# Earlier right-hand sums for the last layer's aggregation, and where they are stored

A Trainium2 kernel in Tile, reviewed for correctness before it was run.

## The reference

~~~python
import numpy as np
import jax
import jax.numpy as jnp
def _softmax(x, axis=-1):
    return jax.nn.softmax(x, axis=axis)
def _gelu(x):
    return jax.nn.gelu(x, approximate=True)
def _silu(x):
    return jax.nn.silu(x)
def _sigmoid(x):
    return jax.nn.sigmoid(x)
def _layernorm(x, axis=-1, eps=1e-5):
    m = jnp.mean(x, axis=axis, keepdims=True)
    v = jnp.var(x, axis=axis, keepdims=True)
    return (x - m) / jnp.sqrt(v + eps)
def _scatter_add(tgt, idx, src, axis=0):
    return tgt.at[idx].add(src)
def _segment_sum(src, seg, n):
    return jax.ops.segment_sum(src, seg, n)
kernel_name = 'mk_adj_resnorm_d2_adj_512_050c91'
def setup_inputs(seed: int = 0):
    np.random.seed(seed)
    _w = jnp.asarray
    def _rec_inputs():
        import jax
        import jax.numpy as jnp
        _gk = jax.random.key(seed)
        x = -0.0002928 + 1 * jax.random.normal(jax.random.fold_in(_gk, 1), (3327, 512), jnp.float32)
        _a = jax.random.bernoulli(jax.random.fold_in(_gk, 2), 0.00961827, (3327, 3327))
        _af = _a.astype(jnp.float32)
        adj = _af
        return x, adj
    x, adj = _rec_inputs()
    def _L0_gnn_setup():
        import jax, jax.numpy as jnp
        import numpy as np
        N = 8192
        D = 512
        L = 2
        NEG_SLOPE = 0.01
        def _gat_layer(x, W, adj):
            proj = x @ W
            Wh, Ws = jnp.split(proj, 2, axis=-1)
            scores = Wh @ Ws.T
            a = jax.nn.softmax(scores, axis=-1) * adj
            out = a @ Wh
            out = out + x
            return jax.nn.leaky_relu(out, NEG_SLOPE)
        key = jax.random.key(seed)
        k1, k2, k3 = jax.random.split(key, 3)
        inputs = jax.random.normal(k1, (N, D), dtype=jnp.float32)
        adj = jax.random.randint(k2, (N, N), 0, 2).astype(jnp.float32)
        W_stack = jax.random.normal(k3, (L, D, 2 * D), dtype=jnp.float32) * (1.0 / np.sqrt(D))
        return {'inputs': inputs, 'adj': adj, 'W_stack': W_stack}
    _L0_gnn_all = _L0_gnn_setup()
    _L0_gnn_in = {k: v for k, v in _L0_gnn_all.items() if k in ('W_stack', )}
    del _L0_gnn_all
    def _L1_gnn_setup():
        import jax, jax.numpy as jnp
        import numpy as np
        def _bin_sign(v):
            return jnp.sign(v)
        def _bin_sign_z(v):
            return jnp.maximum(jnp.sign(v), 0.0)
        key = jax.random.key(seed)
        k1, k2, k3 = jax.random.split(key, 3)
        N, D_IN, D_OUT = (8192, 512, 512)
        x = jax.random.normal(k1, (N, D_IN), dtype=jnp.float32)
        support = jax.random.uniform(k2, (N, N), dtype=jnp.float32)
        weight = jax.random.normal(k3, (D_OUT, D_IN), dtype=jnp.float32)
        return {'x': x, 'support': support, 'weight': weight}
    _L1_gnn_all = _L1_gnn_setup()
    _L1_gnn_in = {k: v for k, v in _L1_gnn_all.items() if k in ('weight', )}
    del _L1_gnn_all
    return {
        "x": x,
        "adj": adj,
        "L0_gnn_W_stack": _L0_gnn_in["W_stack"],
        "L1_gnn_weight": _L1_gnn_in["weight"],
    }
def reference(x, adj, L0_gnn_W_stack, L1_gnn_weight):
    import jax
    import jax.numpy as jnp
    def _L0_gnn_ref(inputs, adj, W_stack):
        import jax, jax.numpy as jnp
        import numpy as np
        N = 8192
        D = 512
        L = 2
        NEG_SLOPE = 0.01
        def _gat_layer(x, W, adj):
            proj = x @ W
            Wh, Ws = jnp.split(proj, 2, axis=-1)
            scores = Wh @ Ws.T
            a = jax.nn.softmax(scores, axis=-1) * adj
            out = a @ Wh
            out = out + x
            return jax.nn.leaky_relu(out, NEG_SLOPE)
        x = inputs
        for l in range(W_stack.shape[0]):
            x = _gat_layer(x, W_stack[l], adj)
        return x
    def _L1_gnn_ref(x, support, weight):
        import jax, jax.numpy as jnp
        import numpy as np
        def _bin_sign(v):
            return jnp.sign(v)
        def _bin_sign_z(v):
            return jnp.maximum(jnp.sign(v), 0.0)
        bw = _bin_sign(weight)
        ba = _bin_sign_z(x)
        xw = ba @ bw.T
        out = support @ xw
        return jax.nn.relu(out)
    x = _layernorm(x + _L0_gnn_ref(x, adj, L0_gnn_W_stack), axis=-1)
    x = _layernorm(x + _L1_gnn_ref(x, adj, L1_gnn_weight), axis=-1)
    return x
_drawn_inputs = setup_inputs
def setup_inputs(seed=0):
    import zlib
    import numpy as np
    out = dict(_drawn_inputs(seed))
    spreads = {}
    factors = {}
    for name, (base, spread) in spreads.items():
        noise = np.random.default_rng([zlib.crc32(name.encode()), seed]).standard_normal(out[name].shape)
        drawn = base * np.exp(spread * noise) if base else spread * noise
        out[name] = jnp.asarray(drawn.astype(out[name].dtype))
    for name, factor in factors.items():
        out[name] = (out[name] * factor).astype(out[name].dtype)
    return out
~~~

## The kernel before

This version passed the check below.

Parts that the change does not touch are left out, as marked.

~~~python
from contextlib import ExitStack
import concourse.bass as bass
import concourse.tile as tile
from concourse import mybir
from concourse.bass import ts
from concourse.masks import make_identity
from concourse._compat import with_exitstack
F32 = mybir.dt.float32
F16 = mybir.dt.float16
F8 = mybir.dt.float8e4
BF16 = mybir.dt.bfloat16
I32 = mybir.dt.int32
AF = mybir.ActivationFunctionType
ALU = mybir.AluOpType
AX = mybir.AxisListType
PSUM = bass.MemoryType.PSUM
P = 128
CT = 4
CW = CT * P
B = 32
HW = CW // 2
NEG_SLOPE = 0.01
EPS = 1e-5
FAR = -1e30
# ... lines 25 to 33 left out
):
    nc = tc.nc
    N, D = x.shape
    L = w_stack.shape[0]
    KD = D // P
    HD = D // 2
    NT = -(-N // P)
    NC = -(-NT // CT)
    NQ = NT // 2
    assert NT % 2 == 0 and D == 4 * P
    def rows(t):
        return min(P, N - t * P)
# ... lines 46 to 53 left out
    keep = ctx.enter_context(tc.tile_pool(name="keep", bufs=1))
    ring = ctx.enter_context(tc.tile_pool(name="ring", bufs=2))
    ops = ctx.enter_context(tc.tile_pool(name="ops", bufs=2))
    small = ctx.enter_context(tc.tile_pool(name="small", bufs=4))
    ps_ch = ctx.enter_context(tc.tile_pool(name="ps_ch", bufs=3, space=PSUM))
    ps_acc = ctx.enter_context(tc.tile_pool(name="ps_acc", bufs=4, space=PSUM))
    ps_tr = ctx.enter_context(tc.tile_pool(name="ps_tr", bufs=1, space=PSUM))
    LOOK = 2 * NQ + 4
    SBUFS = LOOK + 3
    def slot(shape, dtype, name):
        return ring.tile(shape, dtype, tag="s", bufs=SBUFS, name=name)
    ident = keep.tile([P, P], F32, name="ident")
    make_identity(nc, ident)
    ident_h = keep.tile([P, P], BF16, name="ident_h")
    nc.vector.tensor_copy(ident_h, ident)
    eps = keep.tile([P, 1], F32, name="eps")
    nc.vector.memset(eps, EPS)
    mv = keep.tile([P, NT, 2], F32, name="mv")
    nc.vector.memset(mv, 1.0)
    rstd = keep.tile([P, NT], F32, name="rstd")
    cnt = keep.tile([P, NQ * NQ], F16, name="cnt")
    nc.vector.memset(cnt, 0.0)
    pad = P - rows(NT - 1)
    there = keep.tile([P, 2], F32, name="there")
    nc.vector.reduce_sum(there[:, 0:1], ident[:, : P - pad], axis=AX.X)
    nc.vector.tensor_scalar(there[:, 1:2], there[:, 0:1], -1.0, -FAR, ALU.add, ALU.mult)
    wh = [keep.tile([P, 3, HD], F32, name=f"wh{q}") for q in range(NQ)]
    x1_d = tc.dram_tile([N, D], F32, name="x1_d")
    h_d = tc.dram_tile([N, D], F32, name="h_d")
    ba_d = tc.dram_tile([NT, P, D], BF16, name="ba_d")
    xw_d = tc.dram_tile([NT, P, D], F16, name="xw_d")
    adj_d = tc.dram_tile([NQ, P, NQ, 7, P], F8, name="adj_d")
    xs_d = [tc.dram_tile([NQ, P, 8, 2, P], F32, name=f"xs_d{l}") for l in range(L)]
    ws_d = [tc.dram_tile([NQ, P, 4, HD], F32, name=f"ws_d{l}") for l in range(L)]
    gs_d = [tc.dram_tile([NC, P, 7, 2, HW], F32, name=f"gs_d{l}") for l in range(L)]
    def load_rows(eng, dst, src, r):
        cut = r - r % 16
        engines = eng if isinstance(eng, tuple) else (eng,)
        if cut:
            engines[0].dma_start(out=dst[:cut], in_=src[:cut])
# ... lines 94 to 112 left out
    def copy_out(n, dst, src):
        if n % 2:
            nc.scalar.copy(dst, src)
        else:
            nc.vector.tensor_copy(dst, src)
    S1, S2, A11, A12, A21, A22, S3, S4 = range(8)
    B11, B21, B22, T4, T1, T2, T3 = range(7)
    def seven(lane, name, multiply, c11, c12, c21, c22):
        pool, tag = lane
        bank, held = {}, {}
        def product(i, b, start):
            if start:
                bank[b] = pool.tile([P, HW], F32, tag=tag, name=f"p{b}_{name}")
            multiply(i, bank[b], start)
        def copied(i, b):
            if not held:
                two = slot([P, 2, HW], F32, f"h0_{name}"), slot([P, 2, HW], F32, f"h1_{name}")
                held.update(zip(("p1", "p5", "u2", "u3"), (t[:, e] for t in two for e in (0, 1))))
# ... lines 131 to 143 left out
    LEFT = dict(zip(range(1, 8), (A11, A12, S4, A22, S1, S2, S3)))
    RIGHT = dict(zip(range(1, 8), (B11, B21, B22, T4, T1, T2, T3)))
# ... lines 146 to 164 left out
    w_rows, w_laid, wT, m_of, wsum_of, x_first, keys_first = ({} for _ in range(7))
    def turn_x(xT, a, xt):
        nc.vector.transpose(
            xT[:, :, ts(a, P)].rearrange("p k (r v) -> p r k v", v=B),
            xt.rearrange("p r (u k) -> p r k u", u=B),
        )
    def key_sums(l, q, a, xT, between=lambda: None):
# ... lines 172 to 187 left out
    def transpose_w(l, h, k, lane):
        pool, tag = lane
        pt = pool.tile([P, D], F32, tag=tag, name=f"pwT_{l}_{h}_{k}")
# ... lines 191 to 213 left out
    def sums_w(l):
        wsum_of[l] = ops.tile([P, 4, 2, HD], F32, tag="gs", name=f"wsum_{l}")
        def part(k, half):
            lo, hi = w_rows[l, 0, k], w_rows[l, 0, 2 + k]
            b11, b12, b21, b22 = lo[:, :HD], lo[:, HD:], hi[:, :HD], hi[:, HD:]
            t1, t2, t3, t4 = (wsum_of[l][:, i, k] for i in range(4))
            for to, x1, x2 in ((t1, b12, b11), (t2, b22, t1)) if half == 0 else (
                (t3, b22, b12), (t4, b21, t2)
            ):
                nc.vector.tensor_tensor(to, x1, x2, ALU.subtract)
        return [lambda k=k, half=half: part(k, half) for half in range(2) for k in range(2)]
    def product_m(l, lane):
        pm = {}
        def one(d, k):
            if k == 0:
                pool, tag = lane
                pm[d] = pool.tile([P, D], F32, tag=tag, name=f"pm_{l}_{d}")
# ... lines 231 to 236 left out
    def project(l, pre):
        src = x if l == 0 else x1_d
        xTs, rows_of = {}, {}
        def load_x(c):
            rows_of[c] = []
            for t in tiles_of(c):
                some = src[t * P : t * P + rows(t), :]
                if c == 0:
                    xt = slot([P, D], F32, f"xr_{l}_{t}")
                    load_rows(nc.sync, xt, some, rows(t))
                else:
                    xt = slot([P, P // B, P], F32, f"xr_{l}_{t}")
                    if rows(t) < P:
                        nc.gpsimd.memset(xt[:, rows(t) // B :], 0.0)
                    load_laid(nc.sync, xt, some, rows(t))
                rows_of[c].append(xt)
        def transpose_first(lane):
            pool, tag = lane
            xTs[0] = pre.tile([P, KD, CW], F32, tag="xT", bufs=2, name=f"xT_{l}_0")
            pts = [pool.tile([P, CW], F32, tag=tag, name=f"pxt_{l}_{k}") for k in range(KD)]
# ... lines 257 to 262 left out
        def transpose_x(c, a):
            if a == 0:
                xTs[c] = pre.tile([P, KD, CW], F32, tag="xT", bufs=2, name=f"xT_{l}_{c}")
            turn_x(xTs[c], a, rows_of[c][a])
        if l == 0:
            load_x(0)
        else:
            xTs[0] = x_first[l]
        wa = pre.tile([P, KD, D], F32, tag="wa", bufs=1, name=f"wa_{l}")
# ... lines 272 to 278 left out
        if l == 0:
            transpose_first(acc_lane)
        parts = sums_w(l) if l == 0 else []
        wsum = wsum_of[l]
        lo, hi = wa[:, 0:2], wa[:, 2:4]
        wr = {B11: lo[:, :, :HD], B21: hi[:, :, :HD], B22: hi[:, :, HD:]}
        wr.update({i: wsum[:, e] for e, i in enumerate((T1, T2, T3, T4))})
        m = pre.tile([P, KD, D], F32, tag="m", bufs=1, name=f"m_{l}")
        if l == 0:
            m_of[l] = [m[:, 0:2], m[:, 2:4]]
        msum = pre.tile([P, 4, 2, HD], F32, tag="msum", bufs=1, name=f"msum_{l}")
# ... lines 290 to 303 left out
        def project_values(c, a, lane, between=lambda: None):
            q = c * CT // 2 + a
            of = {}
            b12 = slot([P, HD], F32, f"wb12_{l}_{q}")
            b11, b21, b22 = (wh[q][:, i] for i in range(3))
            def multiply(i, bank, start):
                for k in range(2):
                    nc.tensor.matmul(
                        bank, of[LEFT[i]][:, k], wr[RIGHT[i]][:, k],
                        start=(start and k == 0), stop=(k == 1), skip_group_check=True,
                    )
            def done():
# ... lines 316 to 324 left out
        def queries(c, lanes):
            xT = xTs[c]
            gs = {
                i: slot([P, 2, HW], F32, f"gsp_{l}_{c}_{i}")
                for i in (range(7) if len(halves_of(c)) == 2 else (B11, B21))
            }
            def store(*which):
                for i in which:
                    nc.gpsimd.dma_start(out=gs_d[l][c][:, i], in_=gs[i])
            if len(halves_of(c)) == 1:
                def one(e):
                    pg = ps_ch.tile([P, HW], F32, tag="ch", name=f"pg_{l}_{c}_{e}")
                    for k in range(KD):
# ... lines 338 to 340 left out
                        )
                    copy_out(e, gs[B11 if e < 2 else B21][:, e % 2], pg)
                return (
                    None, [lambda e=e: one(e) for e in range(KD)] + [lambda: store(B11, B21)], []
# ... lines 345 to 352 left out
            def multiply(et):
                def go(i, bank, start):
                    for k in range(2):
                        nc.tensor.matmul(
                            bank, ml[LEFT[i]][:, k, ts(et, P)], xr[RIGHT[i]][:, k],
                            start=(start and k == 0), stop=(k == 1), skip_group_check=True,
                        )
                return go
# ... lines 361 to 370 left out
        def sums_m():
            of = left(*m_of[l])
            left_sums(
                *(of[i] for i in (A11, A12, A21, A22, S1, S2, S3, S4)),
                eng=nc.gpsimd if l else nc.vector,
            )
            if l > 0:
# ... lines 378 to 380 left out
        def prepare(c):
            start, *chains[c] = queries(c, (ch_lane, ch_lane if c else acc_lane))
            if start:
                start()
        if l == 0:
            first = project_values(0, 0, ch_lane, lambda: (parts[0](), parts[1]()))
            second = project_values(0, 1, ch_lane)
            first.pop(0)()
            for do in parts[2:]:
                do()
            turns = [lambda k=k: transpose_w(l, 0, k, tr_lane) for k in range(KD)]
            turns += [second.pop(0), lambda: None]
            turns += [lambda k=k: transpose_w(l, 1, k, tr_lane) for k in range(KD)]
            for do in first + second[:2]:
                do()
                turns.pop(0)()
# ... lines 397 to 400 left out
            sums_m()
        else:
            first, second = (
                project_values(0, a, lane) for a, lane in enumerate((ch_lane, acc_lane))
            )
            sums_m()
            weave(first, second, [lambda: prepare(0)])
        for c in range(NC):
            turns = []
# ... lines 410 to 415 left out
            turns = rest + turns
            rest = [chains[c][1].pop()] if chains[c][1] else []
            if c + 2 < NC:
                load_x(c + 2)
            if c == 0:
                weave(*chains[c], turns)
            else:
                one, two = chains[c]
                pairs = pairs_of[c]
# ... lines 425 to 431 left out
    def binary_weight(k, wt):
        neg = ring.tile([P, D], BF16, tag="xr", name=f"neg_w_{k}")
        nc.vector.tensor_scalar(neg, wt, 0.0, None, ALU.is_lt)
        sg = keep.tile([P, D], BF16, name=f"bw_{k}")
        nc.vector.scalar_tensor_tensor(sg, wt, 0.0, neg, ALU.is_gt, ALU.subtract)
        bw.append(sg)
    def attention(l, att):
# ... lines 439 to 443 left out
        WS = 3
        def load_gs(c, i, n=1):
            if i == 0:
                gs[c] = ops.tile([P, 7, 2, HW], F32, tag="gs", bufs=2, name=f"gs_{l}_{c}")
            if i <= (T3 if len(halves_of(c)) == 2 else B21):
                nc.sync.dma_start(out=gs[c][:, i : i + n], in_=gs_d[l][c][:, i : i + n])
        def load_xs(c, q):
            if len(halves_of(c)) == 2:
                groups = (S1, 4), (A22, 3)
            else:
                groups = (A11, 4),
            for i, (a, n) in enumerate(groups):
                t = ops.tile([P, 4 - i, 2, P], F32, tag=f"xs{i}", name=f"xs{i}_{l}_{c}_{q}")
# ... lines 457 to 459 left out
        def product(c, q, bank, a, b, start):
            if start:
                ch[bank] = ps_ch.tile([P, HW], F32, tag="ch", name=f"p{bank}_{l}_{c}_{q}")
            for k in range(2):
                nc.tensor.matmul(
                    ch[bank], xs[c, q, a][:, k], gs[c][:, b, k],
                    start=(start and k == 0), stop=(k == 1), skip_group_check=True,
                )
        def scores(c, q, s):
# ... lines 469 to 474 left out
            def copied(name, bank):
                ch[name] = att.tile([P, HW], F32, tag=name, bufs=1, name=f"{name}_{l}_{c}_{q}")
# ... lines 477 to 506 left out
            def maximum(i):
                t = sc[i, q]
                if q == NQ - 1 and pad:
                    nc.vector.tensor_scalar(
                        t[:, 1], t[:, 1], there[:, 0:1], there[:, 1:2], ALU.mult, ALU.add
                    )
                if q == 1:
                    top[i] = att.tile([P, 2, HW], F32, tag=f"top{i % 2}", bufs=1,
                                      name=f"top_{l}_{i}")
                    nc.vector.tensor_tensor(top[i], sc[i, 0], t, ALU.max)
                elif q > 1:
                    nc.vector.tensor_tensor(top[i], top[i], t, ALU.max)
            if s == 1:
# ... lines 520 to 533 left out
        def column_max(g):
            w = HW // B
            part = small.tile([P, w], F32, tag="mxq", bufs=1, name=f"mxq_{l}_{g}")
            quad = small.tile([P, P // B, w], F32, tag="mx4", bufs=1, name=f"mx4_{l}_{g}")
            whole = small.tile([P, w], F32, tag="mx", bufs=1, name=f"mx_{l}_{g}")
# ... lines 539 to 554 left out
            def back():
                off[g] = att.tile([P, 1, HW], F32, tag=f"off{g % 2}", bufs=1,
# ... lines 557 to 564 left out
        def load_adj(g, q):
            i0, n = half_cols(g)
            at = att.tile([P, 2, HW], F32, tag="adj", bufs=4, name=f"adj_{l}_{g}_{q}")
# ... lines 568 to 593 left out
        def exponential(g, q):
            if q == 0:
                total[g] = att.tile([P, 2, HW], F32, tag="total", name=f"total_{l}_{g}")
# ... lines 597 to 609 left out
        def halved_sums(g, q):
            at = adj[g, q]
            t = adj[g, q, "b"] = att.tile(
# ... lines 613 to 629 left out
        def sums(g, q, s):
            t = att.tile([P, 3, P], F32, tag="as", bufs=3, name=f"as_{l}_{g}_{q}")
# ... lines 632 to 638 left out
        def load_ws(g, q):
            t = att.tile([P, 4, HD], F32, tag="ws", bufs=WS, name=f"ws_{l}_{g}_{q}")
            nc.sync.dma_start(out=t, in_=ws_d[l][q])
            ws[g, q] = t
        def values(g, q):
            sc.pop((g, q))
            a = asum.pop((g, q))
            t = ws.pop((g, q))
            w = wh[q]
            b = w[:, 0], w[:, 1], t[:, 1], t[:, 2], t[:, 0], w[:, 2], t[:, 3]
            if q == 0:
                acc[g] = [
                    ps_acc.tile([P, 2, HD], F32, tag="acc", name=f"acc_{l}_{g}_{i}")
                    for i in range(4)
                ]
            def one(i):
                nc.tensor.matmul(
                    acc[g][i // 2][:, i % 2], a[i], b[i],
                    start=(q == 0 and i % 2 == 0), stop=(q == NQ - 1), skip_group_check=True,
                )
            got = [((i + 0.5) / 7, lambda i=i: one(i)) for i in range(7)]
# ... lines 660 to 665 left out
        def take_out(g, i):
            def s(name):
                out_[name] = att.tile([P, HD], F32, tag=f"o{name}", bufs=1,
                                      name=f"o{name}_{l}_{g}")
                return out_[name]
            if i == 1:
                out_[g] = [
                    ring.tile([P, D], F32, tag="h", name=f"h_{l}_{t}") for t in half_tiles(g)
                ]
            lo, hi = (out_.get(g) or (None, None))
            if i == 1:
                nc.scalar.copy(s("p1"), acc[g][0][:, 0])
                nc.vector.tensor_tensor(lo[:, :HD], acc[g][0][:, 1], out_["p1"], ALU.add)
            elif i == 3:
                nc.vector.tensor_tensor(s("u2"), acc[g][1][:, 0], out_["p1"], ALU.add)
                nc.vector.tensor_tensor(s("u3"), acc[g][1][:, 1], out_["u2"], ALU.add)
            elif i == 5:
                c12 = lo[:, HD:]
                nc.vector.tensor_tensor(c12, acc[g][2][:, 0], out_["u2"], ALU.add)
                nc.vector.tensor_tensor(hi[:, HD:], acc[g][2][:, 0], out_["u3"], ALU.add)
                nc.vector.tensor_tensor(c12, acc[g][2][:, 1], c12, ALU.add)
            elif i == 6:
                nc.vector.tensor_tensor(hi[:, :HD], acc[g][3][:, 0], out_["u3"], ALU.add)
        def finish(g):
            sm = total[g][:, 0]
            nc.gpsimd.tensor_tensor(sm, sm, total[g][:, 1], ALU.add)
            pz = ps_tr.tile([P, 2, P], F32, tag="tr", name=f"pz_{l}_{g}")
            rz = small.tile([P, 2], F32, tag="rz", name=f"rz_{l}_{g}")
# ... lines 694 to 701 left out
            def fetch(i):
                t = mine[i]
                span = slice(t * P, t * P + rows(t))
                for name, src in (("xres", x1_d), ("x0", x)) if last else (("xres", x),):
                    xr = ring.tile([P, D], F32, tag="xr", name=f"{name}_{l}_{t}")
                    load_rows(nc.sync, xr, src[span, :], rows(t))
                    held[i, name] = xr
            def residual(i):
# ... lines 710 to 718 left out
                if last:
                    nc.vector.tensor_tensor(hh[:r], hh[:r], held[i, "x0"][:r], ALU.add)
                load_rows(nc.gpsimd, h_d[span, :] if last else x1_d[span, :], hh, r)
            def sign(i):
                t, hh = mine[i], hs[i]
                r = rows(t)
                st = small.tile([P, 6], F32, tag="bn", name=f"bn_{t}")
                nc.vector.bn_stats(st[:r], hh[:r])
                nc.vector.bn_aggr(mv[:r, t, :], st[:r])
                ba = held[i] = att.tile([P, D], BF16, tag="ba", bufs=1, name=f"ba_{t}")
# ... lines 729 to 731 left out
            def lay(i):
                bt = held[i] = ring.tile([P, P // B, P], BF16, tag="xr", name=f"bt_{mine[i]}")
                load_laid(nc.sync, bt, ba_d[mine[i]], P)
            def turn(i):
                r = rows(mine[i])
                if g < NQ - 2:
                    bt = held[i]
                    held[i] = att.tile([P, KD, P], BF16, tag="baT", bufs=1,
# ... lines 740 to 746 left out
                pt = ps_tr.tile([P, KD, P], BF16, tag="tr", name=f"pbt_{mine[i]}")
                for k in range(KD):
                    nc.tensor.transpose(pt[:, k, :r], by_tile[:r, k], ident_h[:r, :r])
                held[i] = att.tile([P, KD, P], BF16, tag="baT", bufs=1, name=f"baT_{mine[i]}")
                nc.scalar.copy(held[i][:, :, :r], pt[:, :, :r])
            def linear(i):
                t = mine[i]
                r = rows(t)
                pw = ps_tr.tile([P, D], F32, tag="tr", name=f"pxw_{t}")
# ... lines 756 to 759 left out
                if g >= NQ - 2:
                    nc.scalar.copy(xw[t][:r], pw[:r])
                    return
                xh = att.tile([P, D], F16, tag="ba", bufs=1, name=f"xwh_{t}")
                nc.scalar.copy(xh[:r], pw[:r])
                load_rows(nc.gpsimd, xw_d[t], xh, r)
            fetch(0)
            if not last:
                return [norm, lambda: residual(0), lambda: fetch(1), lambda: None,
                        lambda: residual(1)]
            free = [] if g == NQ - 1 else [lambda: None]
            if g < NQ - 2:
                return [
# ... lines 773 to 777 left out
            return [
                *(free if g == NQ - 2 else []), norm, lambda: residual(0), lambda: (sign(0), fetch(1)), *free,
                lambda: turn(0), lambda: linear(0), lambda: residual(1), lambda: sign(1), *free,
                lambda: turn(1), lambda: linear(1),
            ]
        if last:
            wts = {}
            def load_weight(k):
                wts[k] = ring.tile([P, D], F32, tag="h", name=f"wT_{k}")
# ... lines 787 to 790 left out
        else:
            end = len(ahead) - LOOK
            parts = []
            for i in range(2 * KD):
                h, t = divmod(i, KD)
                early[end - 14 + i] = [(0.9, lambda h=h, t=t: load_w_laid(l + 1, h, t))]
                early.setdefault(end - 6 + i, []).append(
                    (0.75, lambda h=h, t=t: turn_w(l + 1, h, t))
                )
            def begin_m():
                m_of[l + 1] = [
                    ops.tile([P, 2, D], F32, tag="xs0", name=f"m{e}_{l + 1}") for e in range(2)
                ]
            early[end + 3] = [(0.9, lambda: load_w(l + 1, 0))]
            n = len(steps) - end - 3
            early[end + 2] = [(0.2, begin_m)]
            for i, do in enumerate(product_m(l + 1, ch_lane)):
                early.setdefault(end + 3 + i * n // (KD * KD), []).append(
                    (0.3 + 0.4 * (i % 2), do)
                )
            early.setdefault(end + 7, []).append((0.6, lambda: parts.extend(sums_w(l + 1))))
            def turn_first(a):
                if a == 0:
                    x_first[l + 1] = ops.tile([P, KD, CW], F32, tag="gs", name=f"xT_{l + 1}_0")
                turn_x(x_first[l + 1], a, laid.pop(0))
            def load_first(a):
                laid.append(slot([P, P // B, P], F32, f"xr_{l + 1}_{a}"))
                load_laid(nc.sync, laid[-1], x1_d[ts(a, P), :], P)
            def keys_of_first(a):
                keys_first[l + 1, a] = key_sums(l + 1, a, a, x_first[l + 1])
            laid, n = [], len(steps)
            for a in range(CT):
                early.setdefault(n - 9 + a, []).append((0.9, lambda a=a: load_first(a)))
                early.setdefault(n - 4 + a // 2, []).append((0.45, lambda a=a: turn_first(a)))
            for a in range(CT // 2):
                early.setdefault(n - 2, []).append((0.6 + a / 10, lambda a=a: keys_of_first(a)))
            for i in range(4):
                early.setdefault(end + 7 + i, []).append((0.65, lambda: parts.pop(0)()))
        first = NQ * (NQ - 3) - 4
        mine = [i for i, e in enumerate(steps) if e[1] % L == l]
        late = [i for i in mine if i >= first][::-1]
        alone = list(range(11 - LOOK, -2, 2))
        room = [i for i, e in enumerate(steps[:first]) if e[1] % L != l and 3 <= e[1] < 10]
        places = alone + [
            room[n * len(room) // (len(late) - len(alone))] for n in range(len(late) - len(alone))
        ]
        blocks = {i: steps[i] for i in mine if i < first}
        blocks.update({i: steps[j] for i, j in zip(places, late)})
        later, after = [], []
        first_products = NQ * NQ - EARLY
        for v in range(-LOOK - 4, len(steps)):
            u = v + LOOK
            if 0 <= v + WS - 1 < len(steps):
                load_ws(*steps[v + WS - 1])
            if 0 <= v + 4 < len(steps):
                load_adj(*steps[v + 4])
            if v + 4 in blocks and (v + 4 < 0 or blocks[v + 4] != steps[v + 4]):
                load_adj(*blocks[v + 4])
            if 0 <= u + 2 < len(ahead):
                c, q, h = ahead[u + 2]
                if h == 0:
                    load_xs(c, q)
            if u == -4:
                load_gs(0, 0, 7)
            c, i = divmod(u - 7, 2 * NQ)
            if 0 <= c < NC - 1 and i % 2 == 0 and i // 2 < 7:
                load_gs(c + 1, i // 2)
            work, after = after, []
            if 0 <= v + 3 < len(steps):
                s3 = steps[v + 3]
                work += [(0.0, lambda: shift(*s3)), (0.12, lambda: exponential(*s3))]
            if 0 <= v + 2 < len(steps):
                s2 = steps[v + 2]
                work += [(0.01, lambda: running(*s2)), (0.4, lambda: masked(*s2))]
            if v + 2 in blocks:
                of = blocks[v + 2]
                work += [
                    (0.6, lambda: halved_sums(*of)), (0.62, lambda: exact(*of)),
                    (0.61, lambda: halved(*of)),
                ]
                after.append((0.5, lambda of=of: keep_blocks(*of)))
            if later:
                work += [(0.7, later.pop(0))]
            if 0 <= u < len(ahead):
                work += scores(*ahead[u])
            if v >= 0:
                work += values(*steps[v])
            work += early.get(v, [])
            if last and 0 <= v - first_products < EARLY:
                p = v - first_products
                work += [(0.5, lambda i=i: aggregate(0, 0, p, i)) for i in BANKS[0]]
            for _, do in sorted(work, key=lambda e: e[0]):
                do()
            if v >= 0 and steps[v][1] == NQ - 1:
                later += finish(steps[v][0])
            if last:
                load_products(v)
        if not last:
            for do in later:
                do()
            return
        fill = [
            (g, b, p, i) for g, b in ((0, 1), (0, 2), (1, 0), (1, 1), (1, 2), (1, 3))
            for p in range(EARLY) for i in BANKS[b]
        ]
        for e, (n, do) in enumerate(zip((4, 16, 44, 8, 10, 12, 12, 8, 7), later)):
            do()
            if e == 6:
                product_sums(EARLY)
            for e in fill[:n]:
                aggregate(*e)
            fill = fill[n:]
        for e in fill:
            aggregate(*e)
        finale(att)
    JL = 2
    NS = -(-NQ // JL)
    EARLY = NQ - 2
    XH = NT // 2
    BANKS = (0, 1), (2, 3), (4, 5), (6,)
    BLOCKS = 0, 1, 4, 5, 3, 6, 2
    xw, xw_tiles, xt, ah, po = {}, [], {}, {}, {}
    def load_products(v):
        first = NQ * (NQ - 3), NQ * NQ - 16
        if v in first:
            xh = ops.tile([P, XH, D], F16, tag="gs", name=f"xw_{len(xw_tiles)}")
            xw_tiles.append(xh)
            for a in range(XH):
                xw[len(xw)] = xh[:, a]
        if v == first[1] and rows(NT - 1) < P:
            nc.gpsimd.memset(xw[NT - 1], 0.0)
        for t in range(2 * NQ - 4):
            g, i = divmod(t, 2)
            made = (g + 1) * NQ - 1 + (7, 13)[i]
            if v == max(made + 3, first[t // XH] + t % XH):
                nc.sync.dma_start(out=xw[t], in_=xw_d[t])
        p = v - NQ * (NQ - 1) - 2
        if 0 <= p < EARLY:
            product_sums(p)
        n = v - NQ * NQ + 3 * NS
        if 0 <= n < 3 * NS:
            load_aggregate(*divmod(n, NS))
    def product_sums(p):
        x1, x2 = xw[2 * p], xw[2 * p + 1]
        xt[p] = wh[p].bitcast(F16).rearrange("p a n -> p (a n)")[:, : 4 * HD].rearrange(
            "p (i n) -> p i n", i=4
        )
        right_sums(x1[:, :HD], x1[:, HD:], x2[:, :HD], x2[:, HD:], *(xt[p][:, i] for i in range(4)))
    def load_aggregate(g, s):
        n = min(JL, NQ - s * JL)
        t = slot([P, JL, 7, P], F8, f"ahl_{g}_{s}")
        nc.sync.dma_start(out=t[:, :n], in_=adj_d[g][:, s * JL : s * JL + n])
        for p in range(n):
            ah[g, s * JL + p] = t[:, p]
    def aggregate(g, b, p, i):
        if p == 0 and (i == BANKS[b][0] or (g, i) == (NQ - 1, 5)):
            pool, tag = (ps_acc, "acc") if g % 2 else (ps_ch, "ch") if b < 3 else (ps_tr, "tr")
            if g == NQ - 1 and i == 5:
                (pool, tag), b = (ps_acc, "acc"), 4
            po[g, b] = pool.tile([P, 2, HD], F32, tag=tag, name=f"agg_{g}_{b}")
        x1, x2, t = xw[2 * p], xw[2 * p + 1], xt.get(p)
        if i < 2:
            of = (x1, x2)[i][:, :HD]
        else:
            of = (t[:, 1], t[:, 2], t[:, 0], x2[:, HD:], t[:, 3])[i - 2]
        own = (g, i) == (NQ - 1, 5)
        nc.tensor.matmul(
            po[g, 4 if own else b][:, i % 2], ah[g, p][:, BLOCKS[i]], of,
            start=(p == 0 and (own or i % 2 == 0)), stop=(p == NQ - 1), skip_group_check=True,
        )
    def finale(att):
        g0 = NQ - 1
        c_of, h_of, tmp, out_of = {}, {}, {}, {}
        nmean = small.tile([P, NT], F32, tag="nmean", bufs=1, name="nmean")
        bad = small.tile([P, 1], F32, tag="bad", bufs=1, name="bad")
        flag = small.tile([1, 1], F32, tag="flag", bufs=1, name="flag")
        flag_i = small.tile([1, 1], I32, tag="flag_i", bufs=1, name="flag_i")
        def constants():
            nc.scalar.activation(rstd, mv[:, :, 1], AF.Sqrt, bias=eps)
            nc.vector.reciprocal(rstd, rstd)
            nc.vector.tensor_scalar(nmean, mv[:, :, 0], -1.0, None, ALU.mult)
        def load_h(g):
            for t in half_tiles(g):
                h = h_of[t] = att.tile([P, D], F32, tag="adj", bufs=4, name=f"ho_{t}")
                load_rows(nc.sync, h, h_d[t * P : t * P + rows(t), :], rows(t))
        def standard(t):
            h = h_of[t][: rows(t)]
            r = rows(t)
            nc.scalar.activation(h, h, AF.Identity, bias=nmean[:r, t : t + 1])
            nc.scalar.activation(h, h, AF.Identity, scale=rstd[:r, t : t + 1])
        def take_out(g, b):
            def s(name):
                tmp[name] = att.tile([P, HD], F32, tag=f"o{name}", bufs=1, name=f"a{name}_{g}")
                return tmp[name]
            if b == 0:
                c_of[g] = [ring.tile([P, D], F32, tag="h", name=f"c_{t}") for t in half_tiles(g)]
            lo, hi = c_of[g]
            k = po[g, b]
            if b == 0:
                nc.scalar.copy(s("p1"), k[:, 0])
                nc.vector.tensor_tensor(lo[:, :HD], k[:, 1], tmp["p1"], ALU.add)
            elif b == 1:
                nc.vector.tensor_tensor(s("u2"), k[:, 0], tmp["p1"], ALU.add)
                nc.vector.tensor_tensor(s("u3"), k[:, 1], tmp["u2"], ALU.add)
            elif b == 2:
                c12 = lo[:, HD:]
                nc.vector.tensor_tensor(c12, k[:, 0], tmp["u2"], ALU.add)
                nc.vector.tensor_tensor(c12, k[:, 1], c12, ALU.add)
                nc.vector.tensor_tensor(hi[:, HD:], k[:, 0], tmp["u3"], ALU.add)
            else:
                nc.vector.tensor_tensor(hi[:, :HD], k[:, 0], tmp["u3"], ALU.add)
        def moments(t, c, tag=""):
            r = rows(t)
            h = h_of[t][:r]
            nc.vector.scalar_tensor_tensor(h, c[:r], 0.0, h, ALU.max, ALU.add)
            st = small.tile([P, 6], F32, tag="bn", name=f"bo{tag}_{t}")
            nc.vector.bn_stats(st[:r], h)
            m2 = small.tile([P, 2], F32, tag="mv2", name=f"mo{tag}_{t}")
            nc.vector.bn_aggr(m2[:r], st[:r])
            rs = small.tile([P, 1], F32, tag="rs", name=f"rs{tag}_{t}")
            nc.scalar.activation(rs[:r], m2[:r, 1:2], AF.Sqrt, bias=eps[:r])
            out_of[t] = m2, rs
        def scaled(t, *engines):
            r = rows(t)
            h = h_of[t][:r]
            m2, rs = out_of[t]
            nc.vector.reciprocal(rs[:r], rs[:r])
            nc.vector.tensor_scalar(h, h, m2[:r, 0:1], rs[:r], ALU.subtract, ALU.mult)
            load_rows(engines, out[t * P : t * P + r, :], h, r)
        def check():
            pb = ps_tr.tile([1, P], F32, tag="tr", name="pbad")
            nc.tensor.transpose(pb, bad, ident)
            nc.vector.reduce_max(flag, pb, axis=AX.X)
            nc.vector.tensor_copy(flag_i, flag)
        product_sums(NQ - 1)
        constants()
        load_h(0)
        for g in range(NQ):
            todo = [
                (b, p, i) for b in range(4) for p in range(NQ) for i in BANKS[b]
                if g > 1 or (g, b) == (0, 3) or p >= EARLY
            ]
            if g == NQ - 1:
                todo = [e for e in todo if e[0] < 2] + [
                    (b, p, i) for b, i in ((3, 6), (2, 4), (2, 5)) for p in range(NQ)
                ]
            work = [
                ((n + 0.5) / len(todo), lambda e=e: aggregate(g, *e))
                for n, e in enumerate(todo)
            ]
            done = {b: (n + 1) / len(todo) for n, (b, p, i) in enumerate(todo)}
            t1, t2 = half_tiles(g)
            if g + 3 < NQ:
                work += [
                    (s / NS, lambda s=s: load_aggregate(g + 3, s)) for s in range(NS)
                ]
            if g + 1 < NQ:
                work.append((0.5, lambda: load_h(g + 1)))
            if g < NQ - 1:
                work += [(0.1, lambda: standard(t1)), (0.4, lambda: standard(t2))]
            if g == NQ - 2:
                work += [(0.96, lambda t=t: standard(t)) for t in half_tiles(g + 1)]
# ... lines 1053 to 1060 left out
            if g > 0:
                u1, u2 = half_tiles(g - 1)
                work += [
                    (0.05, lambda: take_out(g - 1, 3)),
                    (0.12 if g == NQ - 1 else 0.08, lambda: scaled(u1, nc.gpsimd)),
                    (0.1, lambda: moments(u2, c_of[g - 1][1])),
                    (0.2, lambda: scaled(u2, nc.gpsimd)),
# ... lines 1068 to 1071 left out
        with tc.If(inexact < 1) as cmp:
            t1, t2 = half_tiles(g0)
            lo, hi = 0, 1
            st = small.tile([P, 2, 6], F32, tag="be", bufs=1, name="be")
# ... lines 1076 to 1081 left out
            def both():
                m2 = small.tile([P, 2], F32, tag="mv2", name="me")
                nc.vector.bn_aggr(m2, st)
                rs = small.tile([P, 1], F32, tag="rs", name="re")
# ... lines 1086 to 1090 left out
            c1, c2 = c_of[g0]
            nc.vector.tensor_tensor(c2[:, :HD], po[g0, 3][:, 0], tmp["u3"], ALU.add)
            nc.vector.tensor_tensor(c2[:, HD:], po[g0, 2][:, 0], tmp["u3"], ALU.add)
            moments(t2, c2, "e")
            nc.vector.tensor_tensor(c1[:, HD:], po[g0, 2][:, 0], tmp["u2"], ALU.add)
            r = rows(t2)
            m2, rs = out_of[t2]
            nm = small.tile([P, 1], F32, tag="nm", bufs=1, name="nm")
# ... lines 1099 to 1103 left out
            load_rows((nc.sync, nc.gpsimd), out[t2 * P : t2 * P + r, :], h, r)
            nc.vector.tensor_tensor(c1[:, HD:], po[g0, 4][:, 1], c1[:, HD:], ALU.add)
            half(hi)
            both()
            scaled(t1, nc.sync)
        with cmp.Else():
            for t in range(NT):
                r = rows(t)
                pf = ps_acc.tile([P, D], F32, tag="acc", name=f"aggf_{t}")
                for j in range(NT):
# ... lines 1114 to 1118 left out
                    xf = slot([P, D], F32, f"xwf_{t}_{j}")
                    nc.vector.tensor_copy(xf[: rows(j)], xw[j][: rows(j)])
                    nc.tensor.matmul(
                        pf[:r], at[: rows(j), :r], xf[: rows(j)],
                        start=(j == 0), stop=(j == NT - 1),
                    )
                h = h_of[t] = att.tile([P, D], F32, tag="adj", bufs=4, name=f"hf_{t}")
# ... lines 1126 to 1129 left out
    for l in range(L):
        with tc.tile_pool(name=f"pre{l}", bufs=1, reuse_waits="tile") as pre:
            with tc.manual_schedule():
                project(l, pre)
        with tc.tile_pool(name=f"att{l}", bufs=2, reuse_waits="tile") as att:
            with tc.manual_schedule():
                attention(l, att)
_OUTS = [((3327, 512), "float32")]
def kernel(**inputs):
# ... lines 1139 to 1151 left out
    for name, a in laid.items():
        a = _np.ascontiguousarray(a)
        arrays[f"in_{name}_dram"] = a
        args.append(nc.dram_tensor(f"in_{name}_dram", a.shape, _mybir.dt.from_np(a.dtype), kind="ExternalInput").ap())
    for i, (shape, dtype) in enumerate(_OUTS):
        dt = _mybir.dt.from_np(_np.dtype(dtype))
        args.append(nc.dram_tensor(f"out_{i}_dram", shape, dt, kind="ExternalOutput").ap())
# ... lines 1159 to 1163 left out
~~~

## The change

The aggregation products of the second block need four fp16 sums for each pair of `xw` tiles. Until now all of them were written over the `wh` tiles, so none could start before the last column group had read `wh[p]`. The change computes the first six pairs nine or more steps sooner, one pair every second step, and puts them in the `xs0` and `xs1` slots of the `ops` pool, which stand empty once the scores are finished. Pairs 6 to 12 stay in `wh`, and the work near the end of the attention loop is thinned out.

~~~diff
--- before.py
+++ after.py
@@ -908,9 +908,9 @@
     EARLY = NQ - 2
     XH = NT // 2
     BANKS = (0, 1), (2, 3), (4, 5), (6,)
     BLOCKS = 0, 1, 4, 5, 3, 6, 2
-    xw, xw_tiles, xt, ah, po = {}, [], {}, {}, {}
+    xw, xw_tiles, xt, ah, po, room = {}, [], {}, {}, {}, {}
     def load_products(v):
         first = NQ * (NQ - 3), NQ * NQ - 16
         if v in first:
             xh = ops.tile([P, XH, D], F16, tag="gs", name=f"xw_{len(xw_tiles)}")
@@ -924,18 +924,28 @@
             made = (g + 1) * NQ - 1 + (7, 13)[i]
             if v == max(made + 3, first[t // XH] + t % XH):
                 nc.sync.dma_start(out=xw[t], in_=xw_d[t])
         p = v - NQ * (NQ - 1) - 2
-        if 0 <= p < EARLY:
+        if XH // 2 <= p < EARLY:
+            product_sums(p)
+        p, odd = divmod(v - first[0] - XH - 1, 2)
+        if 0 <= p < XH // 2 and not odd:
             product_sums(p)
         n = v - NQ * NQ + 3 * NS
         if 0 <= n < 3 * NS:
             load_aggregate(*divmod(n, NS))
     def product_sums(p):
         x1, x2 = xw[2 * p], xw[2 * p + 1]
-        xt[p] = wh[p].bitcast(F16).rearrange("p a n -> p (a n)")[:, : 4 * HD].rearrange(
-            "p (i n) -> p i n", i=4
-        )
+        if p < 4:
+            if p % 2 == 0:
+                room[0] = ops.tile([P, 2, 4, HD], F16, tag="xs0", name=f"xsum_{p}")
+            xt[p] = room[0][:, p % 2]
+        elif p < XH // 2:
+            xt[p] = ops.tile([P, 4, HD], F16, tag="xs1", name=f"xsum_{p}")
+        else:
+            xt[p] = wh[p].bitcast(F16).rearrange("p a n -> p (a n)")[:, : 4 * HD].rearrange(
+                "p (i n) -> p i n", i=4
+            )
         right_sums(x1[:, :HD], x1[:, HD:], x2[:, :HD], x2[:, HD:], *(xt[p][:, i] for i in range(4)))
     def load_aggregate(g, s):
         n = min(JL, NQ - s * JL)
         t = slot([P, JL, 7, P], F8, f"ahl_{g}_{s}")
~~~

## The check

The check is the build for the chip, then a run in the instruction-level simulator with its race detector on. The run must end, and the outputs must be finite and agree with the reference within bounds. The ways it can end:

A. it passes
B. a data race: two accesses to the same memory (SBUF, PSUM or DRAM) that nothing orders, a PSUM bank conflict among them
C. a semaphore race: a wait that different increments can meet, or an increment or clear that is not ordered with a wait and can change what the wait sees
D. deadlock or hang: instructions wait on each other for ever, whether the build finds the cycle, the simulator stops, or the run times out
E. NaN or inf turns up in an output or on the way
F. wrong values: finite, but they differ from the reference by more than the check allows
G. a read of memory that was never written or still holds another tile's data, or an access out of bounds
H. the build refuses the kernel: no space, an operand or instruction that the hardware rules do not allow, or a check of the builder such as low-precision accumulation
I. the chip stops the program with an error

## The review, before the run

The sizes follow from N = 3327 and D = 512: NT = 26, NQ = 13, NC = 7, HD = 256, XH = 13, EARLY = 11, LOOK = 30. There are 13·13 = 169 steps. `ahead` has 6·13·2 + 13 = 169 entries, because the last chunk has only one half.

**Reuse of the `xs0` and `xs1` slots (least trusted).** Each tag has two slots, and the sums live until the last `aggregate`. No later tile may therefore ask for a slot of either tag.
- `load_xs` runs for `ahead[u + 2]` with u = v + 30. Its last call is index 168, at v = 136.
- The last `scores` call, and so the last matmul reading `xs[c, q, a]`, is at v = 138.
- The new sums start at v = 130 + 13 + 1 = 144, so every old reader comes earlier in program order.
- New `xs0` tiles are made at p = 0 and p = 2, and new `xs1` tiles at p = 4 and p = 5. That is two per tag for two slots.
- The last chunk loads only `(A11, 4)`, so `xs1` has been idle since chunk 5, about v = 125.
- The other `xs0` user, `begin_m`, sits in the branch for a layer that is not last. It takes the same slots at v = 141 there, which supports the timing.
- The visible parts of `finale` and the fallback take their tiles from `att`, `ring`, `small` and PSUM, not from these tags.

Every slot wait points backwards in program order, so the manual schedule has no cycle here. Tile orders the new vector writes after the old DMA writes and matmul reads through the release of the old tiles.

**Sizes.** An `xs0` slot holds 4·2·128·4 = 4096 bytes, and `[P, 2, 4, HD]` in fp16 is 2·4·256·2 = 4096. An `xs1` slot holds 3072 bytes and the new tile needs 2048. No tag grows.

**Inputs of the early sums.** Pairs 0 to 5 read `xw[0]` to `xw[11]`. For these, `max(made + 3, first[0] + t)` equals 130 + t, because `made` is at most 90. The last of them is loaded at v = 141, and `xw[12]`, in the same tile, at v = 142. These are full 128-row tiles, so the sums read nothing unwritten. The data dependency on the loads is tracked.

**Coverage of p.** `divmod(v - 144, 2)` with `not odd` gives p = 0..5 at v = 144, 146, …, 154. Negative values fail `0 <= p`. The first branch, p = v − 158 with `XH // 2 <= p < EARLY`, gives p = 6..10 at v = 164..168. Pairs 11 and 12 still come from `product_sums(EARLY)` and `product_sums(NQ - 1)`. Each pair is made exactly once.

**The `room` pair.** Calls arrive in the order 0, 1, 2, 3, so `room[0]` is renewed at 0 and 2 and its halves are taken by `p % 2`. `xt[p]` keeps its view and the tile stays referenced. `attention` has its own local list called `room`. `product_sums` is a sibling function and closes over the outer dictionary, so the names do not collide. The tuple assignment has six names and six values.

**Shapes and consumers.** `xt[p][:, i]` is still `[P, HD]` fp16, and `aggregate` reads `t[:, 0..3]` as before. The aggregates inside the attention loop start at v = 158 and use only `BANKS[0]`, that is i < 2, which reads `xw` directly. The fill that reads `t` runs after the loop, when all its sums exist.

**`wh` for pairs 6 and up.** `values(12, p)` reads `wh[p]` at v = 156 + p, and the overwrite follows at 158 + p for pairs 6 to 10 and after the loop for pairs 11 and 12, as before. Pairs 0 to 5 are simply no longer overwritten, and no visible code depends on the overwrite.

**PSUM, semaphores, numerics.** No bank, accumulation flag or hand-written semaphore changes. The same subtractions are done in the same dtype, so the values are identical. The remaining doubt is an unseen late user of the two tags in the parts left out.

Chances: A 93%, B 1.5%, C 0.5%, D 2%, E 0.5%, F 1%, G 1%, H 0.4%, I 0.1%.

Forecast: A.

## The result

The version deadlocked.

~~~text
DeadlockException: Deadlock detected!
Tile xsum_2_19202 (needed by I-19203, InstTensorTensor from kernel.py::153) is waiting for a slot of tag 'xs0' of pool 'ops' (bufs=2); all of that tag's slots are held by xs0_1_6_12_19170, xsum_0_19064.
If the tiles on a line above must be live at the same time, raise bufs= for their tag or give some of them another tag.
  line 1169, in kernel: with _tile.TileContext(nc) as tc:
~~~

## The repair

A later version passed the same check. Against the failing version:

~~~diff
--- before.py
+++ after.py
@@ -878,19 +878,19 @@
             work += early.get(v, [])
             if last and 0 <= v - first_products < EARLY:
                 p = v - first_products
                 work += [(0.5, lambda i=i: aggregate(0, 0, p, i)) for i in BANKS[0]]
             for _, do in sorted(work, key=lambda e: e[0]):
                 do()
             if v >= 0 and steps[v][1] == NQ - 1:
                 later += finish(steps[v][0])
             if last:
-                load_products(v)
+                load_products(v, att)
         if not last:
             for do in later:
                 do()
             return
         fill = [
             (g, b, p, i) for g, b in ((0, 1), (0, 2), (1, 0), (1, 1), (1, 2), (1, 3))
             for p in range(EARLY) for i in BANKS[b]
         ]
         for e, (n, do) in enumerate(zip((4, 16, 44, 8, 10, 12, 12, 8, 7), later)):
@@ -899,76 +899,79 @@
                 product_sums(EARLY)
             for e in fill[:n]:
                 aggregate(*e)
             fill = fill[n:]
         for e in fill:
             aggregate(*e)
         finale(att)
     JL = 2
     NS = -(-NQ // JL)
+    SOON = 5
     EARLY = NQ - 2
     XH = NT // 2
     BANKS = (0, 1), (2, 3), (4, 5), (6,)
     BLOCKS = 0, 1, 4, 5, 3, 6, 2
-    xw, xw_tiles, xt, ah, po, room = {}, [], {}, {}, {}, {}
-    def load_products(v):
+    xw, xw_tiles, xt, ah, po = {}, [], {}, {}, {}
+    def load_products(v, att):
         first = NQ * (NQ - 3), NQ * NQ - 16
         if v in first:
             xh = ops.tile([P, XH, D], F16, tag="gs", name=f"xw_{len(xw_tiles)}")
             xw_tiles.append(xh)
             for a in range(XH):
                 xw[len(xw)] = xh[:, a]
         if v == first[1] and rows(NT - 1) < P:
             nc.gpsimd.memset(xw[NT - 1], 0.0)
         for t in range(2 * NQ - 4):
             g, i = divmod(t, 2)
             made = (g + 1) * NQ - 1 + (7, 13)[i]
             if v == max(made + 3, first[t // XH] + t % XH):
                 nc.sync.dma_start(out=xw[t], in_=xw_d[t])
         p = v - NQ * (NQ - 1) - 2
-        if XH // 2 <= p < EARLY:
+        if SOON <= p < EARLY:
             product_sums(p)
-        p, odd = divmod(v - first[0] - XH - 1, 2)
-        if 0 <= p < XH // 2 and not odd:
-            product_sums(p)
+        p, odd = divmod(v - first[0] - XH, 2)
+        if 0 <= p < SOON and not odd:
+            product_sums(p, att)
         n = v - NQ * NQ + 3 * NS
         if 0 <= n < 3 * NS:
             load_aggregate(*divmod(n, NS))
-    def product_sums(p):
+    def product_sums(p, att=None):
         x1, x2 = xw[2 * p], xw[2 * p + 1]
-        if p < 4:
-            if p % 2 == 0:
-                room[0] = ops.tile([P, 2, 4, HD], F16, tag="xs0", name=f"xsum_{p}")
-            xt[p] = room[0][:, p % 2]
-        elif p < XH // 2:
-            xt[p] = ops.tile([P, 4, HD], F16, tag="xs1", name=f"xsum_{p}")
+        if p < SOON:
+            tags = (("xs1",), ("xs1",), ("top1",), ("p1", "u2"), ("p5", "u3"))[p]
+            n = 4 // len(tags)
+            xt[p] = []
+            for tag in tags:
+                pool = ops if tag == "xs1" else att
+                t = pool.tile([P, n, HD], F16, tag=tag, bufs=2 if tag == "xs1" else 1,
+                              name=f"xsum_{p}_{tag}")
+                xt[p] += [t[:, i] for i in range(n)]
         else:
-            xt[p] = wh[p].bitcast(F16).rearrange("p a n -> p (a n)")[:, : 4 * HD].rearrange(
-                "p (i n) -> p i n", i=4
-            )
-        right_sums(x1[:, :HD], x1[:, HD:], x2[:, :HD], x2[:, HD:], *(xt[p][:, i] for i in range(4)))
+            t = wh[p].bitcast(F16).rearrange("p a n -> p (a n)")
+            xt[p] = [t[:, ts(i, HD)] for i in range(4)]
+        right_sums(x1[:, :HD], x1[:, HD:], x2[:, :HD], x2[:, HD:], *xt[p])
     def load_aggregate(g, s):
         n = min(JL, NQ - s * JL)
         t = slot([P, JL, 7, P], F8, f"ahl_{g}_{s}")
         nc.sync.dma_start(out=t[:, :n], in_=adj_d[g][:, s * JL : s * JL + n])
         for p in range(n):
             ah[g, s * JL + p] = t[:, p]
     def aggregate(g, b, p, i):
         if p == 0 and (i == BANKS[b][0] or (g, i) == (NQ - 1, 5)):
             pool, tag = (ps_acc, "acc") if g % 2 else (ps_ch, "ch") if b < 3 else (ps_tr, "tr")
             if g == NQ - 1 and i == 5:
                 (pool, tag), b = (ps_acc, "acc"), 4
             po[g, b] = pool.tile([P, 2, HD], F32, tag=tag, name=f"agg_{g}_{b}")
         x1, x2, t = xw[2 * p], xw[2 * p + 1], xt.get(p)
         if i < 2:
             of = (x1, x2)[i][:, :HD]
         else:
-            of = (t[:, 1], t[:, 2], t[:, 0], x2[:, HD:], t[:, 3])[i - 2]
+            of = (t[1], t[2], t[0], x2[:, HD:], t[3])[i - 2]
         own = (g, i) == (NQ - 1, 5)
         nc.tensor.matmul(
             po[g, 4 if own else b][:, i % 2], ah[g, p][:, BLOCKS[i]], of,
             start=(p == 0 and (own or i % 2 == 0)), stop=(p == NQ - 1), skip_group_check=True,
         )
     def finale(att):
         g0 = NQ - 1
         c_of, h_of, tmp, out_of = {}, {}, {}, {}
         nmean = small.tile([P, NT], F32, tag="nmean", bufs=1, name="nmean")
~~~

## Which parts matter

Each of these was run through the same check:

- only the part of the repair at lines 908 to 908 (from `EARLY = NQ - 2`) of the failing version: deadlocked, as before
- only the part of the repair at lines 965 to 965 (from `of = (t[:, 1], t[:, 2], t[:, 0], x2[:, HD:], t[:, 3])[i - 2]`) of the failing version: was refused by the build ("AssertionError: matmul contraction dimension (K) mismatch: lhsT has 128, rhs has 4 /   line 1170, in kernel: kernel_body(tc, *args) /   line 1146, in kernel_body: attention(l, att)")

## Why

**The fault.** `xsum_0` and `xsum_2` ask for slots of tag `xs0` while `load_xs` is still taking them for the last score chunk. The lines are `room[0] = ops.tile([P, 2, 4, HD], F16, tag="xs0", name=f"xsum_{p}")` and the start rule `divmod(v - first[0] - XH - 1, 2)`. That rule is a fixed trip number and does not follow the end of `ahead`.

**Code order.** The message numbers the tiles 19064 (`xsum_0`), 19170 (`xs0_1_6_12`) and 19202 (`xsum_2`). If the numbers follow code order, as `xsum_2_19202` beside its writer `I-19203` suggests, the block for chunk 6, q = 12 is requested after `xsum_0` and before `xsum_2`.

**Trips.**
- `product_sums` gives p = 0 at the end of v = 144 and p = 2 at the end of v = 148.
- `load_xs` for entry k of `ahead` runs at v = k − 32, because LOOK = 30.
- A load between the two sums therefore means k from 177 to 180. A list of 169 entries cannot hold that.
- Two entries for every block, the last chunk included, give 7·13·2 = 182. Block (6, 12) then starts at k = 6·26 + 24 = 180. It is loaded at the start of trip 148, and its two `scores` calls fall at v = 150 and v = 151.

The code that builds `ahead` is left out above, so 182 is inferred. One line fits it: `first` requests the second `xw` tile, tag `gs`, at v = 153, two trips after entry 181 is scored at v = 151. `begin_m`, the other user of `xs0`, waits for `end + 2` with `end = len(ahead) - LOOK`; that follows the length whatever it is, so it does not confirm 182.

**Who waits for whom.** On that count the order is:
1. `xsum_0` is written at v = 144.
2. `xs0_1_6_12` is loaded at v = 148.
3. The waiter, the first write of `xsum_2`, comes at the end of v = 148.
4. The readers of `xs0_1_6_12` come from v = 150 on.
5. The readers of `xsum_0` come after the loop, in `fill` and the finale.

Both holders were granted before the waiter, and both are released only by readers placed after it. The blocked instruction, an `InstTensorTensor`, stands in front of those readers or of work they need, so neither slot comes free. The evidence does not settle which instruction carries the block from the stuck subtraction to the matmuls of block (6, 12). The body of `right_sums` and most of `scores` are left out.

**The repair.** The lines that remove the fault are those that choose the tags: `(("xs1",), ("xs1",), ("top1",), ("p1", "u2"), ("p5", "u3"))[p]`, with the tile request under them. No sum uses `xs0` any more. The last chunk loads only `(A11, 4)`, which goes to `xs0`, so `xs1` is idle by then. The `att` tags also appear to be idle in that chunk, though the lines that would confirm it are mostly left out.

This is a cure and not a delay: the new start `divmod(v - first[0] - XH, 2)` is v = 143, one trip earlier than before.

Passing `att` exists to reach those tags. Turning `xt[p]` into a list follows from splitting a pair over two tiles, and `of = (t[1], t[2], ...)` only matches that list. Alone, that line was refused with a K mismatch (128 against 4), because `t[1]` then indexes a tile. `SOON = 5` alone deadlocked as before, since nothing in the failing version reads that name. In the full repair it sends pair 5 back to `wh`, which has nothing to do with `xs0`. The tag lines without the earlier start, and a start tied to `len(ahead)` with `xs0` kept, were not run.

## On a chip

The build raises `DeadlockException`, so no program reaches a chip. The order itself is a real fault: the Trainium skill's "Debugging Trainium Hangs" lists an unsatisfiable set of waits as a cause of hangs, and by the code, dropping the wait would put sums over score blocks or earlier sums that are still to be read.

## The review in hindsight

The review named the right place as least trusted, the reuse of `xs0`, but closed it on a wrong count and gave D 2%.

The step was "`ahead` has 6·13·2 + 13 = 169 entries, because the last chunk has only one half." It took the third field of an entry for a column half. The list is consumed by `scores(*ahead[u])`, whose signature is `scores(c, q, s)` with `if s == 1:` inside, so the field looks like a stage of the block. The lines that build the list are left out above, so its length could not be read off, but it was stated as a fact.

The margin was only six trips, from the supposed last matmul at v = 138 to v = 144. Thirteen more entries use it up. Visible code pointed that way: the second `xw` tile, tag `gs`, waits until v = 153, although `gs[6]` would have been free after v = 138 under the count of 169.

Citing `begin_m` at v = 141 as support was circular, since 141 came from the same 169. What that line shows is that the existing user of `xs0` ties itself to `len(ahead)`, while the new one does not.

"That is two per tag for two slots" counted only the new tiles, which for `xs0` rests on the same 169. Before any run, a check with 182 entries would have put the load of block (6, 12) in the same trip as `xsum_2`.

## What to carry to other kernels

When long-lived tiles move into the slots of an existing tag, find the last request and the last read of that tag's old tiles in code order, and place the new tiles so that every request of the tag finds a slot whose last read comes before it in that order. If the length of the list that drives the old requests is inferred, work the margin out again for the longest list the code allows. A start at a fixed trip number deserves suspicion when another user of the tag derives its start from that list's length. A tag that the last phase does not use is safer than one it is about to finish with: here the sums could start even earlier once they left `xs0`.
